# Two relational graph layers with gated edges, then a mixture of experts

A Trainium2 kernel in raw Bass, and a series of changes to it. Each change is traced through the code, then its result is given.

The kernel walks four phases in one step order: SA and SC treat node tiles, SB and SD treat edge tiles of layers one and two, and the expert groups follow. In SA GpSimd turns means and variances into reciprocal deviations, ScalarE normalises, TensorE transposes into `tpb` and multiplies into `outb`, and each operand is split into a high part from ScalarE and a low part from VectorE. In an edge phase rows are gathered by GpSimd, gated, multiplied by the weights of their relation, copied to `msg` by ScalarE and added into `y1` or `z` by an accumulating scatter. Buffers rotate over two or four slots, and hand-overs are counted semaphores whose awaited values are mostly worked out from the step index, either a constant or a register expression inside a loop.

## The inputs

The reference program's inputs, by name, type and shape:

~~~text
x: float32 [10000, 512]
src: int32 [5000]
dst: int32 [5000]
edge_type_2: int32 [5000]
L0_gnn_basis1: float32 [30, 512, 512]
L0_gnn_att1: float32 [2, 30]
L0_gnn_gate_w1: float32 [2, 512, 1]
L0_gnn_root1: float32 [512, 512]
L0_gnn_bias1: float32 [512]
L0_gnn_basis2: float32 [30, 512, 512]
L0_gnn_att2: float32 [2, 30]
L0_gnn_gate_w2: float32 [2, 512, 1]
L0_gnn_root2: float32 [512, 512]
L0_gnn_bias2: float32 [512]
L0_ffn_gate_w: float32 [8, 512]
L0_ffn_gate_b: float32 [8]
L0_ffn_sw1: float32 [2, 64, 512]
L0_ffn_sb1: float32 [2, 64]
L0_ffn_sw2: float32 [2, 512, 64]
L0_ffn_sb2: float32 [2, 512]
L0_ffn_rw1: float32 [8, 64, 512]
L0_ffn_rb1: float32 [8, 64]
L0_ffn_rw2: float32 [8, 512, 64]
L0_ffn_rb2: float32 [8, 512]
~~~

## The kernel

This version passes the check below. Parts that the changes do not touch are left out, as marked.

~~~python
from contextlib import ExitStack
import concourse.bass as bass
from concourse import mybir
F32 = mybir.dt.float32
F32R = mybir.dt.float32r
I32 = mybir.dt.int32
ALU = mybir.AluOpType
ACT = mybir.ActivationFunctionType
AX_X = mybir.AxisListType.X
P = 128
EPS = 1e-5
class Pos:
    def __init__(self, k, i=None, step=0):
        self.k, self.i, self.step = k, i, step
    def __add__(self, n):
        return Pos(self.k + n, self.i, self.step)
    def times(self, a, b=0):
        c = a * self.k + b
        return c if self.i is None else self.i * (a * self.step) + c
    def div(self, n):
        assert self.step % n == 0
        return Pos(self.k // n, self.i, self.step // n)
    def mod(self, n):
        assert self.step % n == 0
        return self.k % n
def wait(eng, sem, value):
    if not isinstance(value, int) or value > 0:
        eng.wait_ge(sem, value)
def gnn_moe_kernel(nc, x, src, dst, etype, basis, att, gate_w, root, bias,
                   moe_gate_wT, moe_gate_b, w1T, sb1, rb1, w2T, sb2, rb2, out):
    N, H = x.shape
    E = src.shape[0]
    KC = H // P
    NB = basis[0].shape[0]
    R = att[0].shape[0]
    NE = rb1.shape[0]
    FH = w1T.shape[1]
    FC = FH // P
    NT = N // P + 1
    TAIL = N - P
    NG = NT // 2
    assert N % P and NT == 2 * NG + 1 and NT % 8 == 7
    ET = (E + R * (P - 1)) // P
    assert ET % 4 == 1
    ER, EC = 125, E // 125
    ISUB = 120 // NB
    BP = NB * ISUB
    CS = P // 4
    TRASH = N
    NQ = N // (4 * P) + 1
    QT = 4
    QLAST = 3
    A0, B0, C0, D0 = 0, NT, NT + ET, 2 * NT + ET
    SA, SB, SC, SD = "A", "B", "C", "D"
    y1 = nc.dram_tensor("y1", (N + P, H), F32, kind="Internal").ap()
    z = nc.dram_tensor("z", (N + P, H), F32, kind="Internal").ap()
    records = nc.dram_tensor("records", (P * ET, 2), I32, kind="Internal").ap()
    src_rows = nc.dram_tensor("src_rows", (ET, P), F32, kind="Internal").ap()
    w_dram = [nc.dram_tensor(f"w_dram{l}", (R * ISUB, P, H), F32, kind="Internal").ap() for l in range(2)]
    ctx = ExitStack()
    with ctx:
# ... lines 62 to 71 left out
        def sb(name, shape, dt=F32):
            return place(name, shape, dt)[0]
# ... lines 74 to 134 left out
        w2l, e4 = place("w2l", [P, FC, H], F32R, at=e3)
        root1h, a1 = place("root1h", [P, KC, H], F32R, at=common)
        root1l, a2 = place("root1l", [P, KC, H], F32R, at=a1)
        basis_t, a3 = place("basis_t", [BP, 2, 4, H], at=a2)
        wevac, a4 = place("wevac", [P, 2, 2, H], at=a3)
# ... lines 140 to 143 left out
        m_at = top[0]
        same = sb("same", [P, ET, P], F32R)
        stage0, s1 = place("stage0", [P, KC, H], at=m_at)
        stage1, s2 = place("stage1", [P, KC, H], at=s1)
# ... lines 148 to 158 left out
        eh, el = sb("eh", [P, 2, H], F32R), sb("el", [P, 2, H], F32R)
        msg = sb("msg", [P, 2, H])
        scratch = sb("scratch", [P, H])
        assert top[0] <= nc.sbuf_usable_end, (top[0], nc.sbuf_usable_end)
        top[0] = late
# ... lines 164 to 180 left out
        rc = sb("rc", [P, QT])
        pr = sb("pr", [P, QT, NE])
        mx8 = sb("mx8", [P, QT, 8])
        topv = sb("topv", [P, QT, 8])
        rest = sb("rest", [P, QT, NE])
        cw = sb("cw", [P, QT, NE])
        cwh = sb("cwh", [P, QT, NE], F32R)
        cw3 = sb("cw3", [P, QT, 3, NR2])
        assert top[0] <= nc.sbuf_usable_end, (top[0], nc.sbuf_usable_end)
        bank = [ctx.enter_context(nc.psum_tensor(f"bank{i}", [P, 512], F32)) for i in range(8)]
        tpb, outb, wb, cnt = bank[0:2], bank[2:4], bank[4:6], bank[6]
        def sem(name):
            return ctx.enter_context(nc.semaphore(name))
        s_edges = sem("edges_loaded")
        s_small = sem("small_loaded")
        s_root = [sem("root1_loaded"), sem("root2_loaded")]
        s_pool = sem("pool_consts")
        s_const = sem("consts_made")
        s_apart = [sem("vector_waited"), sem("gpsimd_waited")]
        s_zero_rows = sem("trash_rows_zeroed")
        s_chain = sem("vector_chain")
        s_rooth = sem("root_hi")
        s_rootl = sem("root_lo")
        s_cnt = sem("relation_counted")
        s_pos = sem("positions_known")
        s_fill = sem("records_filled")
        s_rec = sem("record_scattered")
        s_recl = sem("records_loaded")
        s_slots = sem("slots_unpacked")
        s_srow = sem("src_rows_stored")
        s_srcb = sem("src_rows_broadcast")
        s_same = sem("same_known")
        s_sidx = sem("scatter_rows_known")
        s_xin = [sem(f"tile_pair_loaded{i}") for i in range(4)]
        s_stat = sem("stats_known")
        s_norm = sem("tile_normalised")
        s_tp = sem("transposed")
        s_hi = sem("hi_written")
        s_lo = sem("lo_written")
        s_mm = sem("product_done")
        s_y = sem("y_written")
        s_msg = sem("message_written")
        s_ystore = [sem(f"y_stored{i}") for i in range(2)]
        s_gx = [sem(f"gathered{i}") for i in range(4)]
# ... lines 225 to 240 left out
        s_bn = sem("tile_moments")
        s_ag = sem("tile_mean_and_variance")
        s_rs = sem("pair_rstd")
        s_ebn = sem("edge_moments")
        s_eag = sem("edge_mean_and_variance")
        s_ers = sem("edge_rstd")
        s_ri = sem("record_in_ring")
        s_dup = sem("repeats_counted")
        s_qbn = sem("group_moments")
# ... lines 250 to 265 left out
        s_up = sem("up_done")
        s_ge = sem("gelu_done")
        s_bc = sem("weight_spread")
        s_gs = sem("weighted")
        s_gh = sem("hidden_hi")
        s_gl = sem("hidden_lo")
        s_lg = sem("logits_done")
        s_l2 = sem("logits_shifted")
        s_ex = sem("exp_done")
        s_cw3 = sem("weights_known")
        s_cwt = sem("weights_transposed")
        s_ct = sem("weights_ready")
        s_dn = sem("down_done")
        s_oe = sem("out_written")
        s_ost = [sem(f"out_stored{i}") for i in range(4)]
        def wait_apart(eng, sem, value):
            wait(eng, sem, value)
            if not isinstance(value, int):
                eng.sem_inc(s_apart[0 if eng.engine == mybir.EngineType.DVE else 1], 1)
        def phase_of(S):
            for name, first, count in ((SA, A0, NT), (SB, B0, ET), (SC, C0, NT), (SD, D0, ET)):
                if first <= S < first + count:
                    return name, S - first
            return None, 0
        START = {SA: A0, SB: B0, SC: C0, SD: D0}
        NODES_BEFORE = {SA: 0, SC: NT}
        EDGES_BEFORE = {SB: 0, SD: ET}
        LAYER = {SA: 0, SB: 0, SC: 1, SD: 1}
        class Step:
            def __init__(self, phase, t):
                self.phase, self.t = phase, t
                self.node = phase in (SA, SC)
                self.layer = LAYER[phase]
                self.T = t + START[phase]
                if self.node:
                    self.n = t + NODES_BEFORE[phase]
                    self.g = t.div(2)
# ... lines 303 to 305 left out
        def later(st, ahead):
            if st.t.i is not None:
                return Step(st.phase, st.t + ahead)
            name, k = phase_of(st.T.k + ahead)
            return None if name is None else Step(name, Pos(k))
        def walk(eng, step):
            for phase, count, unroll in ((SA, NT, 8), (SB, ET, 4), (SC, NT, 8), (SD, ET, 4)):
                stop = 2 * CS - 8 if unroll == 8 else (count - 6) // unroll * unroll
                for t in range(unroll):
                    step(Step(phase, Pos(t)))
                with eng.Fori(1, stop // unroll) as i:
                    for k in range(unroll):
                        step(Step(phase, Pos(k, i, unroll)))
                for t in range(stop, count):
                    step(Step(phase, Pos(t)))
        def w_step(st):
            if not st.node or st.t.mod(2) == 0 or (st.t.i is None and st.t.k >= 2 * CS):
                return None
            return st.t.div(2) + CS * st.layer
        def pair_rows(table, g, tiles):
            if tiles == 1:
                return table[TAIL:N, :].rearrange("(p j) d -> p j d", j=1)
            pairs = table[0:2 * P * NG, :].rearrange("(g p j) d -> g p j d", p=P, j=2)
            if g.i is None:
                return pairs[g.k]
            return pairs[bass.ds(g.times(1), 1)].rearrange("g p j d -> p (g j) d")
        def is_tail(st):
            return st.t.i is None and st.t.k == NT - 1
        def walk_groups(eng, group):
            for q in range(4):
                group(Pos(q))
            with eng.Fori(1, NQ // 4 - 1) as i:
                for k in range(4):
                    group(Pos(k, i, 4))
            for q in range(NQ - 4, NQ):
                group(Pos(q))
        def tiles_of(q):
            return QLAST if q.i is None and q.k == NQ - 1 else QT
        def missing(q):
            return q.i is None and q.k >= NQ
        block = ctx.enter_context(nc.Block())
        @block.sync
        def _(sp):
            def load_pair(phase, g):
                gg = g + (NG + 1) * LAYER[phase]
                tiles = 1 if g.i is None and g.k == NG else 2
                table = x if phase == SA else y1
                sp.dma_start(xin[:, gg.mod(4), 0:tiles, :], pair_rows(table, g, tiles)).then_inc(s_xin[gg.mod(4)], 16)
            def load_basis(layer, c):
                rows = basis[layer].rearrange("b (s i) o -> (b s) i o", s=ISUB)
                sl = slice(4 * c.k, 4 * c.k + 4) if c.i is None else bass.ds(c.times(4), 4)
                cg = c + CS * layer
                sp.dma_start(basis_t[:, cg.mod(2), :, :], rows[:, sl, :]).then_inc(s_bin[cg.mod(2)], 16)
            def store_w(layer, u):
                ug = u + CS // 2 * layer
# ... lines 361 to 368 left out
            def step(st):
                if not st.node:
                    if st.phase == SB and st.t.i is None and st.t.k == 0:
                        flush_stores(SA)
                        return
                    if st.phase == SD and st.t.i is None and st.t.k == 0:
                        flush_stores(SC)
                        load_experts()
                    return
                if st.phase == SC and st.t.i is None and st.t.k == 0:
                    sp.wait_ge(s_scat, 16 * ET)
                    for g in range(4):
                        if g == 0:
                            sp.wait_ge(s_norm, NT)
                        load_pair(SC, Pos(g))
                j = st.t.mod(2)
                c = w_step(st)
                if c is not None:
                    if st.t.i is not None or st.t.k < 2 * CS - 4:
                        wait(sp, s_w, c.times(1, 1))
                        load_basis(st.layer, st.t.div(2) + 2)
                    if st.t.mod(4) == 3:
                        store_w(st.layer, st.t.div(4))
                if st.t.i is None and st.t.k == 2 * CS + 1:
                    for i in range(2):
                        sp.wait_ge(s_wst[i], 64 * (CS // 4) * (st.layer + 1))
                    if st.layer:
                        sp.wait_ge(s_mm, C0)
                    sp.dma_start(wrl[:, :, :].bitcast(F32), w_dram[st.layer].rearrange("m i o -> i m o")).then_inc(s_wl, 16)
                if j == 1:
                    more = st.t.i is not None or st.g.k + 4 <= NG
                    if more:
                        if st.phase == SA:
                            wait(sp, s_norm, st.n.times(1, 1))
                        else:
                            wait(sp, s_tp, st.T.times(1, 1))
                        load_pair(st.phase, st.g + 4)
                    if st.t.i is not None or st.t.k > 1:
                        store_pair(st.phase, st.g + (-1))
# ... lines 408 to 417 left out
            def flush_stores(phase):
                for g in range(NG - 1 if NT % 2 else NG, NG + 1):
                    store_pair(phase, Pos(g))
            def load_experts():
                sp.wait_ge(s_mm, D0)
                sp.wait_ge(s_ystore[0], 16 * (NG + 1))
                sp.wait_ge(s_ystore[1], 16 * (NG + 1))
                sp.dma_start(stage_w1[:], w1T.rearrange("(k p) f -> p k f", p=P)).then_inc(s_stw, 16)
                sp.dma_start(stage_w2[:], w2T.rearrange("(c p) d -> p c d", p=P)).then_inc(s_stw, 16)
# ... lines 427 to 438 left out
            sp.dma_start(stage1[:], root[1].rearrange("(k p) o -> p k o", p=P)).then_inc(s_root[1], 16)
            sp.wait_ge(s_const, 1)
            sp.dma_start(records.rearrange("(p t) c -> p t c", p=P), fill_rec[:]).then_inc(s_fill, 16)
            sp.dma_start(y1[N:N + P, :], zeros[:]).then_inc(s_zero_rows, 16)
            sp.dma_start(z[N:N + P, :], zeros[:]).then_inc(s_zero_rows, 16)
# ... lines 444 to 451 left out
            def walk_sp(st):
                if st.phase == SC and st.t.i is None and st.t.k == 0:
                    for c in range(2):
                        load_basis(1, Pos(c))
                step(st)
# ... lines 457 to 464 left out
            def q_tiles(q):
                return QLAST if q.i is None and q.k == NQ - 1 else QT
# ... lines 467 to 483 left out
            def group(q):
                if q.i is not None or q.k > 0:
                    store_group(q + (-1))
                load_group(q + 3)
# ... lines 488 to 492 left out
        def _(pool):
# ... lines 494 to 496 left out
            pool.memset(fill_rec[:], 0).then_inc(s_pool, 1)
            pool.iota(e_iota[:], [[1, EC]], base=0, channel_multiplier=EC,
                      allow_small_or_imprecise_dtypes=True).then_inc(s_pool, 1)
            pool.iota(t_iota[:], [[1, ET + 1]], base=0, channel_multiplier=0,
# ... lines 501 to 507 left out
            pool.affine_select(out=ident[:], in_=ident[:], compare_op=ALU.not_equal, fill=1.0, base=0,
                               pattern=[[-1, P]], channel_multiplier=1).then_inc(s_pool, 1)
            pool.affine_select(out=lower[:], in_=ones[:], compare_op=ALU.is_gt, fill=0.0, base=0,
                               pattern=[[-1, P]], channel_multiplier=1).then_inc(s_pool, 1)
            pool.affine_select(out=before[:], in_=ones[:], compare_op=ALU.is_gt, fill=0.0, base=0,
# ... lines 513 to 521 left out
                               pattern=[[-1, NE], [0, 64]], channel_multiplier=1).then_inc(s_pool, 1)
            pool.wait_ge(s_pool, 16)
            pool.affine_select(out=picks, in_=picks, compare_op=ALU.not_equal, fill=1.0, base=-2 * NR2,
                               pattern=[[-1, NE], [0, 64]], channel_multiplier=1).then_inc(s_pool, 1)
            pool.wait_ge(s_pool, 17)
            pool.tensor_copy(sel[:], picks).then_inc(s_pool, 1)
            pool.wait_ge(s_pool, 18)
            pool.sem_inc(s_const, 1)
            for l in range(2):
                for r in range(R):
                    pool.dma_start(att_c[:, l, r:r + 1],
                                   att[l][r].rearrange("(b a) -> b a", a=1).to_broadcast([NB, ISUB])
                                   .rearrange("b (s a) -> b s a", a=1)).then_inc(s_recl, 16)
            def rstd_of(r, m, mean, var, key, index, done):
                n = r.shape[-1]
                pool.tensor_scalar(r, var, EPS, None, ALU.add).then_inc(key, 1)
                wait(pool, key, index.times(2, 1))
                pool.tensor_tensor(r, r, minus_half[:, 0:n], ALU.pow).then_inc(key, 1)
                wait_apart(pool, key, index.times(2, 2))
                for i in range(n):
                    ins = pool.tensor_scalar(m[:, i:i + 1], mean[:, i:i + 1], r[:, i:i + 1], -1.0, ALU.mult, ALU.mult)
                ins.then_inc(done, 1)
            def pair_rstd(g):
                s, n = g.mod(4), 1 if g.i is None and g.k == NG else 2
                wait_apart(pool, s_ag, g.times(2, n))
                rstd_of(rstd[:, s, 0:n], nmr[:, s, 0:n], mv[:, s, 0:n, 0], mv[:, s, 0:n, 1], s_rs,
                        g, s_stat)
            for g in range(4):
                pair_rstd(Pos(g))
            pool.wait_ge(s_fill, 16)
            pool.wait_ge(s_pos, 1)
            def records_and_rstd(i):
                for k in range(4):
                    pair_rstd(Pos(k + 4, i, 4))
                    for c in (Pos(2 * k, i, 8), Pos(2 * k + 1, i, 8)):
                        s, sl = c.mod(2), slice(c.k, c.k + 1) if i is None else bass.ds(c.times(1), 1)
                        wait(pool, s_rec, c.times(16))
                        pool.tensor_copy(r_pos[:, s:s + 1], e_pos[:, sl])
                        pool.tensor_copy(r_rec[:, s, :], e_rec[:, sl, :].rearrange("p c a -> p (c a)")).then_inc(s_ri, 1)
                        wait_apart(pool, s_ri, c.times(1, 1))
                        pool.indirect_dma_start(out=records, in_=r_rec[:, s, :], in_offset=None,
                                                out_offset=bass.IndirectOffsetOnAxis(ap=r_pos[:, s:s + 1], axis=0))\
                            .then_inc(s_rec, 16)
            records_and_rstd(None)
            with pool.Fori(1, EC // 8) as i:
                records_and_rstd(i)
            pairs_done = 4 + EC // 8 * 4
            pair_rstd(Pos(pairs_done))
            pool.wait_ge(s_rec, 16 * EC)
            rec = fill_rec
            pool.dma_start(rec[:], records.rearrange("(p t) c -> p t c", p=P)).then_inc(s_recl, 16)
            pair_rstd(Pos(pairs_done + 1))
            pool.wait_ge(s_recl, 16 * (2 * R + 1))
            pool.tensor_copy(src_slot[:], rec[:, :, 0]).then_inc(s_slots, 1)
            pool.tensor_copy(dst_slot[:], rec[:, :, 1]).then_inc(s_slots, 1)
            pool.wait_ge(s_slots, 2)
            with nc.allow_non_contiguous_dma(reason="5248 words, once"):
                pool.dma_start(src_rows.rearrange("t p -> p t"), src_slot[:]).then_inc(s_srow, 16)
            for g in range(pairs_done + 2, pairs_done + 4):
                pair_rstd(Pos(g))
            pool.wait_ge(s_srow, 16)
            pool.wait_ge(s_rooth, 2)
            pool.wait_ge(s_rootl, 2)
            pool.dma_start(same[:, :, :].bitcast(F32).rearrange("p t i -> p (t i)"),
                           src_rows.rearrange("(a t) p -> a (t p)", a=1).to_broadcast([P, ET * P])).then_inc(s_srcb, 16)
            def gather(st):
                e = st.e
                wait(pool, s_xn, e.times(1, -3))
                sl = slice(st.t.k, st.t.k + 1) if st.t.i is None else bass.ds(st.t.times(1), 1)
                pool.tensor_copy(gidx[:, e.mod(4):e.mod(4) + 1], dst_slot[:, sl]).then_inc(s_gi, 1)
                wait_apart(pool, s_gi, e.times(1, 1))
                pool.indirect_dma_start(out=gx[:, e.mod(4), :], out_offset=None, in_=x if st.phase == SB else y1,
                                        in_offset=bass.IndirectOffsetOnAxis(ap=gidx[:, e.mod(4):e.mod(4) + 1], axis=0))\
                    .then_inc(s_gx[e.mod(4)], 16)
            def scatter(st):
                e = st.e
                wait(pool, s_scat, e.times(16))
                sl = slice(st.t.k, st.t.k + 1) if st.t.i is None else bass.ds(st.t.times(1), 1)
                pool.tensor_copy(sidx[:, e.mod(2):e.mod(2) + 1], scat_slot[:, sl]).then_inc(s_si, 1)
                wait(pool, s_msg, e.times(1, 1))
                wait_apart(pool, s_si, e.times(1, 1))
                pool.indirect_dma_start(out=y1 if st.phase == SB else z,
                                        out_offset=bass.IndirectOffsetOnAxis(ap=sidx[:, e.mod(2):e.mod(2) + 1], axis=0),
                                        in_=msg[:, e.mod(2), :], in_offset=None, compute_op=ALU.add)\
                    .then_inc(s_scat, 16)
            def edge_rstd(st):
                s = st.e.mod(4)
                wait_apart(pool, s_eag, st.e.times(1, 1))
                rstd_of(erstd[:, s, :], enmr[:, s, :], emv[:, s, 0:1], emv[:, s, 1:2], s_ers,
                        st.e, s_est)
            def edges(phase):
                def one(t):
                    if t.i is not None or 0 <= t.k + 9 < ET:
                        gather(Step(phase, t + 9))
                    if phase == SB and (t.i is not None or 0 <= t.k + 6 < ET):
                        edge_rstd(Step(phase, t + 6))
                    if t.i is None and t.k < 0:
                        return
                    if t.i is None and t.k == 0:
                        if phase == SB:
                            pool.wait_ge(s_sidx, 1)
                            pool.wait_ge(s_zero_rows, 32)
# ... lines 624 to 628 left out
                for t in range(-9, 4):
                    one(Pos(t))
                with pool.Fori(1, (ET - 9) // 4) as i:
                    for k in range(4):
                        one(Pos(k, i, 4))
                for t in range((ET - 9) // 4 * 4, ET):
                    one(Pos(t))
            for g in range(pairs_done + 4, NG + 1):
                pair_rstd(Pos(g))
            edges(SB)
            edges(SD)
            pool.wait_ge(s_scat, 32 * ET)
            def group(q):
                if not missing(q + 3):
                    add_x(q + 3)
                if not missing(q + 2):
                    group_rstd(q + 2)
            def group_rstd(q):
                s, n = q.mod(2), tiles_of(q)
                wait_apart(pool, s_qag, q.times(QT, n))
                rstd_of(qrstd[:, s, 0:n], qnmr[:, s, 0:n], qmv[:, s, 0:n, 0], qmv[:, s, 0:n, 1], s_qrs,
                        q, s_qst)
# ... lines 651 to 662 left out
        def _(act):
# ... lines 664 to 671 left out
            def hi(st):
                wait(act, s_tp, st.T.times(1, 1))
                wait(act, s_mm, st.T.times(1, -1))
                s = st.T.mod(2)
                f = ACT.Relu if st.phase == SC else ACT.Copy
                act.activation(th[:, s, :], tpb[s][:], f).then_inc(s_hi, 1)
            def edge_xn(st):
                s = st.e.mod(4)
                wait(act, s_el, st.e.times(1, -3))
                if st.phase == SB:
                    wait(act, s_est, st.e.times(1, 1))
                    act.activation(xn_e[:, s, :], gx[:, s, :], ACT.Identity, bias=enmr[:, s, :],
# ... lines 684 to 687 left out
            def edge_gated(st):
                s, s2 = st.e.mod(4), st.e.mod(2)
                wait(act, s_gate, st.e.times(1, 1))
                act.activation(gate[:, s:s + 1], logit[:, s:s + 1], ACT.Sigmoid).then_inc(s_sig, 1)
                wait(act, s_sig, st.e.times(1, 1))
                wait(act, s_tp, st.T.times(1, -1))
                act.activation(eh[:, s2, :], xn_e[:, s, :], ACT.Copy, scale=gate[:, s:s + 1]).then_inc(s_eh, 1)
            def message(st):
                wait(act, s_mm, st.T.times(1, 1))
                wait(act, s_scat, st.e.times(16, -16))
                act.activation(msg[:, st.e.mod(2), :], outb[st.T.mod(2)][:], ACT.Copy).then_inc(s_msg, 1)
            def w_evac(c):
                u = c.div(2)
# ... lines 701 to 704 left out
            def w_hi(layer, m):
                act.wait_ge(s_wl, 16 * (layer + 1))
                act.activation(wrh[:, m, :], wrl[:, m, :].bitcast(F32), ACT.Copy).then_inc(s_wh, 1)
            def expert_hi(n):
                act.wait_ge(s_stw, 32)
                if n < FC:
                    o, i = w1h[:].rearrange("p k f -> p (k f)"), stage_w1[:].rearrange("p k f -> p (k f)")
                else:
                    o, i = w2h[:].rearrange("p k f -> p (k f)"), stage_w2[:].rearrange("p k f -> p (k f)")
                m = n % FC
                act.activation(o[:, 512 * m:512 * m + 512], i[:, 512 * m:512 * m + 512], ACT.Copy).then_inc(s_ewh, 1)
            def step(st):
                a1, a2, a4, b1_ = later(st, 1), later(st, 2), later(st, 4), later(st, -1)
                into_c = a1 and a1.phase == SC and st.phase == SB
                if into_c:
                    message(b1_)
                    message(st)
                if a1:
                    hi(a1)
                if a2 and not a2.node:
                    edge_gated(a2)
                if b1_ and not b1_.node and not into_c and not (b1_.phase == SB and st.node):
                    message(b1_)
                c = w_step(st)
                if c is not None:
                    w_evac(c)
                if a2 and a2.phase == SA:
                    norm(a2)
                if a4 and not a4.node:
                    edge_xn(a4)
                if st.t.i is None:
                    if st.phase == SA and st.t.k == 1:
                        act.wait_ge(s_root[1], 16)
                        act.activation(root2h[:], stage1[:], ACT.Copy).then_inc(s_rooth, 1)
                    if st.node and 70 <= st.t.k < 78:
                        w_hi(st.layer, st.t.k - 70)
                    if st.phase == SD and 36 <= st.t.k:
                        expert_hi(2 * (st.t.k - 36))
                        expert_hi(2 * (st.t.k - 36) + 1)
            norm(Step(SA, Pos(0)))
# ... lines 745 to 780 left out
            def q_exp(q):
                n = tiles_of(q)
                wait(act, s_l2, q.times(1, 1))
                act.activation(ex[:, 0:n, :], lg2[:, 0:n, :], ACT.Exp).then_inc(s_ex, 1)
            def q_weights(q):
                n = tiles_of(q) * P
                wait(act, s_cwt, q.times(1, 1))
                act.activation(cwt[:, q.mod(2), 0:n], bank[7][0:3 * NR2, 0:n], ACT.Copy).then_inc(s_ct, 1)
# ... lines 789 to 811 left out
        def _(pe):
            def product(out_ap, hi_t, lo_t, hi_m, lo_m, ks, start=True, stop=True):
                ks = list(ks)
                for k in ks:
                    for a, b in ((hi_t, hi_m), (lo_t, hi_m), (hi_t, lo_m)):
                        first = start and k == ks[0] and a is hi_t and b is hi_m
                        last = stop and k == ks[-1] and b is lo_m
                        ins = pe.matmul(out_ap, a(k), b(k), start=first, stop=last)
                return ins
            pe.wait_ge(s_const, 1)
            pe.wait_ge(s_cnt, 1)
            pe.matmul(cnt[0:ER, 0:1], before[0:ER, 0:ER], e_scan[:, EC - 1:EC], start=True, stop=True)
            pe.matmul(cnt[:, 1:2], ones[0:ER, :], e_scan[:, EC - 1:EC], start=True, stop=True).then_inc(s_cnt, 1)
            def transpose(st):
                s = st.T.mod(2)
                wait(pe, s_lo, st.T.times(1, -1))
                if st.node:
                    if st.phase == SA:
                        wait(pe, s_norm, st.n.times(1, 1))
                        source = xn_a[:, st.t.mod(2), :]
                    else:
                        if st.t.mod(2) == 0:
                            wait(pe, s_xin[st.gg.mod(4)], st.gg.div(4).times(16, 16))
                        source = xin[:, st.gg.mod(4), st.t.mod(2), :]
                    for k in range(KC):
                        ins = pe.transpose(tpb[s][:, k * P:(k + 1) * P], source[:, k * P:(k + 1) * P], ident[:])
                    ins.then_inc(s_tp, 1)
                else:
                    if st.phase == SB and st.t.i is None and st.t.k == 0:
                        pe.wait_ge(s_same, ET)
                    wait(pe, s_el, st.e.times(1, 1))
                    s2 = st.e.mod(2)
                    m = same[:, st.t.k, :] if st.t.i is None else same[:, bass.ds(st.t.times(1), 1), :].rearrange("p t i -> p (t i)")
                    for k in range(KC):
                        pe.matmul(tpb[s][:, k * P:(k + 1) * P], eh[:, s2, k * P:(k + 1) * P], m, start=True, stop=False)
                        ins = pe.matmul(tpb[s][:, k * P:(k + 1) * P], el[:, s2, k * P:(k + 1) * P], m, start=False, stop=True)
                    ins.then_inc(s_tp, 1)
            def multiply(st):
                s = st.T.mod(2)
                wait(pe, s_lo, st.T.times(1, 1))
                before2 = later(st, -2)
                if before2:
                    if before2.node:
                        wait(pe, s_y, before2.n.times(1, 1))
                    else:
                        wait(pe, s_msg, before2.e.times(1, 1))
                if st.node:
                    rh, rl = (root1h, root1l) if st.layer == 0 else (root2h, root2l)
                    ins = product(outb[s][:], lambda k: th[:, s, k * P:(k + 1) * P], lambda k: tl[:, s, k * P:(k + 1) * P],
                                  lambda k: rh[:, k, :], lambda k: rl[:, k, :], range(KC))
                else:
                    sl = slice(st.t.k, st.t.k + 1) if st.t.i is None else bass.ds(st.t.times(1), 1)
                    r = pe.value_load(rel[0:1, sl], min_val=0, max_val=R - 1)
                    def w(t):
                        return lambda k: t[:, bass.ds(r * ISUB + k, 1), :].rearrange("p m o -> p (m o)")
                    ins = product(outb[s][:], lambda k: th[:, s, k * P:(k + 1) * P], lambda k: tl[:, s, k * P:(k + 1) * P],
                                  w(wrh), w(wrl), range(KC))
                ins.then_inc(s_mm, 1)
            def w_rows(c, layer):
                wait(pe, s_bin[c.mod(2)], c.div(2).times(16, 16))
                wait(pe, s_wv, c.times(1, -1))
                for j in range(4):
                    ins = pe.matmul(wb[c.mod(2)][32 * j:32 * j + 32, :], att_block[layer][:], basis_t[:, c.mod(2), j, :],
                                    start=True, stop=True, tile_position=(0, 32 * j))
                ins.then_inc(s_w, 1)
            def step(st):
                a1 = later(st, 1)
                into_c = a1 and a1.phase == SC and st.phase == SB
                if a1 and not into_c:
                    transpose(a1)
                if st.t.i is None and st.t.k == 0:
                    if st.phase == SA:
                        pe.wait_ge(s_rootl, 1)
                    if st.phase == SB:
                        pe.wait_ge(s_wlo, R * ISUB)
                    if st.phase == SC:
                        pe.wait_ge(s_rootl, 2)
                    if st.phase == SD:
                        pe.wait_ge(s_wlo, 2 * R * ISUB)
                multiply(st)
                if into_c:
                    transpose(a1)
                c = w_step(st)
                if c is not None:
                    w_rows(c, st.layer)
            transpose(Step(SA, Pos(0)))
            walk(pe, step)
            pe.wait_ge(s_scat, 32 * ET)
            pe.wait_ge(s_ewl, 2 * FC)
            pe.wait_ge(s_qs, 1)
            def q_transpose(q, k):
                n = tiles_of(q)
                if k == 0:
                    wait(pe, s_qn, q.times(QT, n))
                wait(pe, s_qtl, q.times(KC, k - 1))
                for j in range(n):
                    ins = pe.transpose(tpb[k % 2][:, j * P:(j + 1) * P], tn[:, j, k * P:(k + 1) * P], ident[:])
                ins.then_inc(s_qtp, 1)
            def up(q, c):
                n = tiles_of(q) * P
# ... lines 912 to 971 left out
        def _(dve):
            chained = [0]
            def link(ins):
                chained[0] += 1
                ins.then_inc(s_chain, 1)
                dve.wait_ge(s_chain, chained[0])
            dve.wait_ge(s_edges, 48)
            dve.wait_ge(s_const, 1)
            link(dve.tensor_scalar(e_zero[:], e_type[:], 0, None, ALU.is_equal))
            dve.tensor_tensor_scan(e_scan[:], ones[0:ER, 0:EC], e_zero[:], 0.0, ALU.mult, ALU.add).then_inc(s_cnt, 1)
            dve.tensor_copy(e_rec[:, :, 0], e_src[:])
            link(dve.tensor_copy(e_rec[:, :, 1], e_dst[:]))
# ... lines 984 to 1011 left out
            def pair_stats(st):
# ... lines 1013 to 1017 left out
                if j == n - 1:
                    wait_apart(dve, s_bn, st.n.times(1, 1))
                    for i in range(n):
                        dve.bn_aggr(mv[:, par, i, :], bn[:, par, i, :]).then_inc(s_ag, 1)
            def lo(st):
                wait(dve, s_hi, st.T.times(1, 1))
                s = st.T.mod(2)
                if st.phase == SC:
                    ins = dve.scalar_tensor_tensor(out=tl[:, s, :], in0=tpb[s][:], scalar=0.0, in1=th[:, s, :].bitcast(F32),
                                                   op0=ALU.max, op1=ALU.subtract)
# ... lines 1028 to 1045 left out
            def edge_gate(st):
                s = st.e.mod(4)
                sl = slice(st.t.k, st.t.k + 1) if st.t.i is None else bass.ds(st.t.times(1), 1)
                r = dve.value_load(rel[0:1, sl], min_val=0, max_val=R - 1)
                wait(dve, s_xn, st.e.times(1, 1))
                wait(dve, s_gate, st.e.times(1))
                dve.scalar_tensor_tensor(out=scratch[:], in0=xn_e[:, s, :], scalar=1.0,
                                         in1=gatew[st.layer][:, bass.ds(r, 1), :].rearrange("p r d -> p (r d)"),
                                         op0=ALU.mult, op1=ALU.mult, accum_out=logit[:, s:s + 1]).then_inc(s_gate, 1)
            def edge_lo(st):
                s, s2 = st.e.mod(4), st.e.mod(2)
                wait(dve, s_eh, st.e.times(1, 1))
                dve.scalar_tensor_tensor(out=el[:, s2, :], in0=xn_e[:, s, :], scalar=gate[:, s:s + 1],
                                         in1=eh[:, s2, :].bitcast(F32), op0=ALU.mult, op1=ALU.subtract).then_inc(s_el, 1)
            def w_lo(layer, m):
                dve.wait_ge(s_wh, R * ISUB * layer + m + 1)
                dve.tensor_tensor(wrl[:, m, :], wrl[:, m, :].bitcast(F32), wrh[:, m, :].bitcast(F32),
                                  ALU.subtract).then_inc(s_wlo, 1)
            def expert_lo(n):
                dve.wait_ge(s_ewh, n + 1)
                if n < FC:
                    o, i, h = w1l, stage_w1, w1h
                else:
                    o, i, h = w2l, stage_w2, w2h
                m = slice(512 * (n % FC), 512 * (n % FC) + 512)
                o, i, h = (t[:].rearrange("p k f -> p (k f)")[:, m] for t in (o, i, h))
                dve.tensor_tensor(o, i, h.bitcast(F32), ALU.subtract).then_inc(s_ewl, 1)
            def find_repeats(first, count):
                last = min(first + count, ET)
                for t in range(first, last):
                    dve.tensor_scalar(same[:, t, :], same[:, t, :].bitcast(F32), src_slot[:, t:t + 1], None,
                                      ALU.is_equal).then_inc(s_same, 1)
                dve.wait_ge(s_same, last)
                wait(dve, s_dup, first)
                for t in range(first, last):
                    dve.scalar_tensor_tensor(out=msg[:, 1, (t - first) * P:(t - first + 1) * P], in0=same[:, t, :].bitcast(F32), scalar=1.0, in1=lower[:],
                                             op0=ALU.mult, op1=ALU.mult, accum_out=dups[:, t:t + 1]).then_inc(s_dup, 1)
            def scatter_rows():
                dve.wait_ge(s_dup, ET)
                link(dve.tensor_scalar(keep[:], dups[:], 0.5, None, ALU.is_lt))
                link(dve.tensor_scalar(dups[:], src_slot[:], trash_f[:, 0:1], None, ALU.subtract))
                link(dve.tensor_tensor(dups[:], dups[:], keep[:], ALU.mult))
                dve.tensor_scalar(scat_slot[:], dups[:], trash_f[:, 0:1], None, ALU.add).then_inc(s_sidx, 1)
            def step(st):
                a1, a2, a3, a6, b1_ = (later(st, n) for n in (1, 2, 3, 6, -1))
                if a1:
                    lo(a1)
                if a2 and not a2.node:
                    edge_lo(a2)
                if b1_ and b1_.node:
                    y_out(b1_)
                if a3 and not a3.node:
                    edge_gate(a3)
                if a6 and a6.phase == SA:
                    pair_stats(a6)
                if a6 and a6.phase == SB:
                    edge_stats(a6)
                if st.t.i is None:
                    if st.phase == SA and st.t.k == 1:
                        dve.wait_ge(s_rooth, 2)
                        dve.tensor_tensor(root2l[:], stage1[:], root2h[:].bitcast(F32), ALU.subtract).then_inc(s_rootl, 1)
                    if st.phase == SA and st.t.k == 64:
                        dve.wait_ge(s_srcb, 16)
                    if st.phase == SA and 64 <= st.t.k < 78:
                        find_repeats(3 * (st.t.k - 64), 3)
                    if st.phase == SA and st.t.k == 78:
                        scatter_rows()
                    if st.node and 70 <= st.t.k < 78:
                        w_lo(st.layer, st.t.k - 70)
                    if st.phase == SD and 36 <= st.t.k:
                        expert_lo(2 * (st.t.k - 36))
                        expert_lo(2 * (st.t.k - 36) + 1)
# ... lines 1118 to 1151 left out
            def q_lo(q, k):
                n, s = tiles_of(q) * P, q.mod(2)
                wait(dve, s_qth, q.times(KC, k + 1))
                dve.tensor_tensor(ttl[:, s, k, 0:n], tpb[k % 2][:, 0:n], tth[:, s, k, 0:n].bitcast(F32),
                                  ALU.subtract).then_inc(s_qtl, 1)
# ... lines 1157 to 1162 left out
            def g_lo(q, c):
                n = tiles_of(q) * P
                wait(dve, s_gh, q.times(FC, c + 1))
                source = gel[:, (5 * q.k) % 2, 0:n] if c == 0 else gsc[:, (c - 1) % 2, 0:n]
                dve.tensor_tensor(gtl[:, c, 0:n], source, gth[:, c, 0:n].bitcast(F32), ALU.subtract).then_inc(s_gl, 1)
            def steps(q, total):
                done = [0]
                def chain(ins, last=False):
                    done[0] += 1
                    ins.then_inc(s_rt, 1)
                    wait_apart(dve, s_rt, q.times(total, done[0]))
                return chain, done
            ROUTER = 13
# ... lines 1176 to 1206 left out
            def q_out(q, j):
                wait(dve, s_dn, q.times(QT, j + 1))
                zt = zr[:, q.mod(4), j, :]
                dve.tensor_tensor(zt, wb[j % 2][:], zt, ALU.add).then_inc(s_oe, 1)
# ... lines 1211 to 1239 left out
def kernel(**inputs):
# ... lines 1241 to 1255 left out
    for name, a in laid.items():
        a = _np.ascontiguousarray(a)
        arrays["in_" + name] = a
        ap[name] = nc.dram_tensor("in_" + name, a.shape, _mybir.dt.from_np(a.dtype), kind="ExternalInput").ap()
    out = nc.dram_tensor("out", f["x"].shape, _mybir.dt.from_np(f["x"].dtype), kind="ExternalOutput").ap()
# ... lines 1261 to 1268 left out
~~~

## The check

Each version is built for the chip and then run in the instruction-level simulator with its race detector on. The run must end, and the outputs must be finite and agree with the reference within bounds. A version can fail by a data race (a PSUM bank conflict among them), a semaphore race, a deadlock, NaN or inf, wrong values, a read of memory that it has not written, or a refusal by the build. The simulator fills memory that was never written with NaN and refuses most reads of bytes that still belong to an earlier tile.

## Change 1, to the kernel above

~~~diff
--- before.py
+++ after.py
@@ -197,13 +197,13 @@
         s_pool = sem("pool_consts")
         s_const = sem("consts_made")
         s_apart = [sem("vector_waited"), sem("gpsimd_waited")]
+        s_fill = sem("records_filled")
         s_zero_rows = sem("trash_rows_zeroed")
         s_chain = sem("vector_chain")
         s_rooth = sem("root_hi")
         s_rootl = sem("root_lo")
         s_cnt = sem("relation_counted")
         s_pos = sem("positions_known")
-        s_fill = sem("records_filled")
         s_rec = sem("record_scattered")
         s_recl = sem("records_loaded")
         s_slots = sem("slots_unpacked")
@@ -550,21 +550,19 @@
                 pair_rstd(Pos(g))
             pool.wait_ge(s_fill, 16)
             pool.wait_ge(s_pos, 1)
-            def records_and_rstd(i):
+            with pool.Fori(0, EC // 8) as i:
                 for k in range(4):
                     pair_rstd(Pos(k + 4, i, 4))
                     for c in (Pos(2 * k, i, 8), Pos(2 * k + 1, i, 8)):
-                        s, sl = c.mod(2), slice(c.k, c.k + 1) if i is None else bass.ds(c.times(1), 1)
+                        s = c.mod(2)
                         wait(pool, s_rec, c.times(16))
-                        pool.tensor_copy(r_pos[:, s:s + 1], e_pos[:, sl])
-                        pool.tensor_copy(r_rec[:, s, :], e_rec[:, sl, :].rearrange("p c a -> p (c a)")).then_inc(s_ri, 1)
+                        pool.tensor_copy(r_pos[:, s:s + 1], e_pos[:, bass.ds(c.times(1), 1)])
+                        pool.tensor_copy(r_rec[:, s, :], e_rec[:, bass.ds(c.times(1), 1), :].rearrange("p c a -> p (c a)"))\
+                            .then_inc(s_ri, 1)
                         wait_apart(pool, s_ri, c.times(1, 1))
                         pool.indirect_dma_start(out=records, in_=r_rec[:, s, :], in_offset=None,
                                                 out_offset=bass.IndirectOffsetOnAxis(ap=r_pos[:, s:s + 1], axis=0))\
                             .then_inc(s_rec, 16)
-            records_and_rstd(None)
-            with pool.Fori(1, EC // 8) as i:
-                records_and_rstd(i)
             pairs_done = 4 + EC // 8 * 4
             pair_rstd(Pos(pairs_done))
             pool.wait_ge(s_rec, 16 * EC)
~~~

The peeled first call of `records_and_rstd` and the `pool.Fori(1, EC // 8)` loop become one `pool.Fori(0, EC // 8)` loop, and `s_fill` is declared earlier. Two things are to be checked: whether the register-valued waits in `pair_rstd` and on `s_rec` and `s_ri` hold the right counts at `i` = 0, and whether each `r_pos` and `r_rec` slot is rewritten only after the scatter that reads it has finished.

`Pos(k + 4, i, 4)` is pair 4i + k + 4, so `g.times(2, n)` asks `s_ag` for 8i + 2k + 10. At `i` = 0 and k = 0 that is 10, two `bn_aggr` for each of pairs 0 to 4. Pairs 0 to 3 left `s_rs` at 8, and pair 4 waits for 9 after its `tensor_scalar` and 10 after its `pow`. Column c waits for `s_rec` at 16c, which is 0 for the first column and met at once, and for `s_ri` at c + 1. These are the constants of the peeled call, so the counts are right.

The slot is `c.mod(2)`. Before column c is copied, c scatters have been issued and 16c needs all 16 counts of each, so the reader of that slot has finished. `s_ri` is raised by the `r_rec` copy only. The Trainium skill (TensorE: Matmul & The Clock Gate) calls GPSIMD strict FIFO per Q7 core, so that completion also covers the `r_pos` copy. `EC // 8` trips of eight scatters keep the total, and declaring `s_fill` earlier alters no wait.

Verdict: it passes the check.

Result: the version passed the check.

## Change 2, on top of change 1

~~~diff
--- before.py
+++ after.py
@@ -550,7 +550,7 @@
                 pair_rstd(Pos(g))
             pool.wait_ge(s_fill, 16)
             pool.wait_ge(s_pos, 1)
-            with pool.Fori(0, EC // 8) as i:
+            def records_and_rstd(i):
                 for k in range(4):
                     pair_rstd(Pos(k + 4, i, 4))
                     for c in (Pos(2 * k, i, 8), Pos(2 * k + 1, i, 8)):
~~~

The line `with pool.Fori(0, EC // 8) as i:` becomes `def records_and_rstd(i):`, with the body and the lines after it unchanged. Two things are to be checked: whether `s_stat` is still raised for every pair that a later normalisation waits on, and whether the scatters into `records` that bring `s_rec` to `16 * EC` are issued before `pool.wait_ge(s_rec, 16 * EC)`.

`s_stat` is raised once per `pair_rstd` call, as `done` in `rstd_of`. The calls for pairs 0 to 3 leave it at 4. No line calls `records_and_rstd`, so GpSimd goes on to `pair_rstd(Pos(pairs_done))`, which waits for `s_ag` at 2 * `pairs_done` + 2. `pairs_done` is at least 8, so that is 18 or more.

ScalarE in SA step 6 calls `hi` for tile 7 and then `norm` for tile 8, the first tile of pair 4, which needs a fifth count of `s_stat`. It parks there, before `hi` of tile 8. VectorE in step 6 has taken `pair_stats` up to tile 12, so `s_ag` is 12. In step 7 its `lo(a1)` waits for `s_hi` at 9, which only `hi` of tile 8 gives. ScalarE waits for GpSimd, GpSimd for VectorE, VectorE for ScalarE: the circle is closed.

The scatters sit in the same uncalled body, so `pool.wait_ge(s_rec, 16 * EC)` could never be met either. It stands behind the `pair_rstd` call where GpSimd is already parked.

Verdict: it deadlocks.

Result: the version deadlocked.

~~~text
DeadlockException: Deadlock detected!
simulate(): machine quiescent with 18 timeline(s) still parked — deadlock:
  Core 0: ACT waits for PL, PL waits for DVE, DVE waits for ACT.
  The program has branches, so an instruction said to be still to come may never run.
  Core 0: ACT is stuck at I-2082 (EventSemaphore, just before kernel.py:668): stats_known (Sem126) is 4 and must be >= 5. PL I-962 (Tenso
~~~

## Change 3, on top of change 1

~~~diff
--- before.py
+++ after.py
@@ -721,7 +721,7 @@
                     hi(a1)
                 if a2 and not a2.node:
                     edge_gated(a2)
-                if b1_ and not b1_.node and not into_c and not (b1_.phase == SB and st.node):
+                if b1_ and not b1_.node:
                     message(b1_)
                 c = w_step(st)
                 if c is not None:
~~~

The ScalarE `step` now calls `message(b1_)` whenever the previous step is an edge step, without the `into_c` and SB-to-node conditions. Two things are to be checked: whether `s_msg` rises exactly once per edge, so that its counts match `st.e` in `scatter` and `multiply`, and whether every `message` reads `outb` and writes `msg` while no other engine is using those slots.

`src_rows` holds 5248 words, so `ET` is 41. At the last SB step the `into_c` branch calls `message(b1_)` and `message(st)` for edges 39 and 40, which brings `s_msg` to 41, one per edge. `hi(a1)` follows. The new condition then calls `message(b1_)` for edge 39 again, and the first SC step repeats edge 40, so `s_msg` reaches 43.

Edge 39 is step `C0` - 2 and the first SC tile is step `C0`, so both use the same `outb` buffer. TensorE's `multiply` of that tile waits for `s_lo` at `C0` + 1, which follows from `hi(a1)`, and for `s_msg` at `ET` - 1, which the first message of edge 39 gave. The second one is issued behind `hi(a1)`, so neither wait covers its read. By the Trainium skill (PSUM — Partial Sum Buffer) two engines on one bank and quadrant collide, reads included.

The two surplus counts would also let `scatter` of the first SD edge pass its `s_msg` wait early. SD comes after all of SC, so the bank conflict is met first.

Verdict: it fails with a data race.

Result: the version failed with a data race.

~~~text
PsumBankConflict: PSUM bank conflict (core 0): PE WRITE(bank2) and the earlier Activation READ(bank2) both use PSUM bank 2, partitions 0-31, and nothing orders them: the earlier instruction is Activation instruction #407 and engine PE is only synchronized with Activation instructions through #406. Two engines may not access one 2048-byte PSUM bank within the same 32-partition quadrant at the same time, reads included and whether or not their bytes overlap (here partitions 0-127 on Activation and 0-127 on PE): the bank is one single-ported RAM per partition and the hardware does not arbitrate. On trn2 the NEFF runs to completion and NRT reports TRAINIUM_NC_ERROR_TYPE_PSUM_COLLISION (NRT_EXEC_COMPLETED_WITH_ERR, code 1004), a colliding read can return corrupted data and a colliding Activation or DVE write is mostly dropped; measured for every pairing of a PE write, an Activation read or write and a DVE read or write in one block, clean across quadrants and across banks. Order the two with a semaphore wait, or put them on different banks. (neuron-cc's scheduler fences such pairs, in a pass concourse does not run; Tile serializes the accesses to each PSUM bank.)
[cut]
~~~

## Change 4, on top of change 1

~~~diff
--- before.py
+++ after.py
@@ -874,8 +874,7 @@
                 ins.then_inc(s_w, 1)
             def step(st):
                 a1 = later(st, 1)
-                into_c = a1 and a1.phase == SC and st.phase == SB
-                if a1 and not into_c:
+                if a1:
                     transpose(a1)
                 if st.t.i is None and st.t.k == 0:
                     if st.phase == SA:
@@ -887,8 +886,6 @@
                     if st.phase == SD:
                         pe.wait_ge(s_wlo, 2 * R * ISUB)
                 multiply(st)
-                if into_c:
-                    transpose(a1)
                 c = w_step(st)
                 if c is not None:
                     w_rows(c, st.layer)
~~~

The TensorE `step` now calls `transpose(a1)` before `multiply(st)` at every step, including the last step of SB. Two things are to be checked: whether the `s_xin` wait in the first SC `transpose` can be met before the last SB `multiply` is issued, and whether the order of `s_tp` and `s_mm` at that boundary suits the `into_c` branch of the ScalarE `step`.

At the last SB step `a1` is the first SC tile, and its `transpose` waits on `s_xin` for a pair of `y1`. SP issues that load in the SC branch of its `step`, behind `sp.wait_ge(s_scat, 16 * ET)`. With `ET` = 41 (5248 words in `src_rows`) that is 656, all 41 SB scatters. The scatter of edge 40 waits for `s_msg` at 41, and `message` of edge 40 waits for `s_mm` at `C0`. Only `multiply(st)` of this step raises `s_mm` to `C0`, and it now stands behind the `transpose` in TensorE's stream.

The circle is closed: TensorE waits for SP's load, SP for GpSimd's last scatter, GpSimd for ScalarE's message, ScalarE for TensorE's product. `s_scat` can reach 640 and no more.

At the second place, the `into_c` branch of ScalarE calls `message(st)` before `hi(a1)`, so it takes `s_mm` first and `s_tp` second, while TensorE would now give them the other way round. ScalarE parks in `message(st)`, and no engine can move.

Verdict: it deadlocks.

Result: the version deadlocked.

~~~text
DeadlockException: Deadlock detected!
simulate(): machine quiescent with 16 timeline(s) still parked — deadlock:
  Core 0: ACT waits for PE, PE waits for SP, SP waits for PL, PL waits for ACT.
  The program has branches, so an instruction said to be still to come may never run.
  Core 0: ACT is stuck at I-2858 (EventSemaphore, just before kernel.py:696): product_done (Sem131) is 119 and must be >= 120. PE I-6227 (Matmult, kernel.py:817) would add 1, but comes 27 instructions after I-6161, where PE is stuck; 56 more instructions would add to it.
  Core 0: PE is stuck at I-6161 (Matmult, kernel.py:835): tile_pair_loaded0 (Sem122) is 160 and must be >= 176. SP I-466 (DMACopy, kernel.py:353) would add 16, bu
~~~

## Change 5, on top of change 1

~~~diff
--- before.py
+++ after.py
@@ -196,7 +196,6 @@
         s_root = [sem("root1_loaded"), sem("root2_loaded")]
         s_pool = sem("pool_consts")
         s_const = sem("consts_made")
-        s_apart = [sem("vector_waited"), sem("gpsimd_waited")]
         s_fill = sem("records_filled")
         s_zero_rows = sem("trash_rows_zeroed")
         s_chain = sem("vector_chain")
@@ -281,7 +280,7 @@
         def wait_apart(eng, sem, value):
             wait(eng, sem, value)
             if not isinstance(value, int):
-                eng.sem_inc(s_apart[0 if eng.engine == mybir.EngineType.DVE else 1], 1)
+                eng.wait_ge(s_const, 1)
         def phase_of(S):
             for name, first, count in ((SA, A0, NT), (SB, B0, ET), (SC, C0, NT), (SD, D0, ET)):
                 if first <= S < first + count:
~~~

The two `s_apart` semaphores are removed, and `wait_apart` follows a register-valued wait with `eng.wait_ge(s_const, 1)` instead of a `sem_inc`. Two things are to be checked: whether `s_const` has reached 1 and stays there at every such call on VectorE and GpSimd, and whether the register-valued wait and the instruction after the added wait still build and stay in order.

`pool.sem_inc(s_const, 1)` stands behind `pool.wait_ge(s_pool, 18)` in GpSimd's setup, ahead of the first `pair_rstd` and so of every `wait_apart` printed for that engine. VectorE has `dve.wait_ge(s_const, 1)` near the top of its block, before its tile statistics. No printed line lowers or resets `s_const`. The added wait therefore finds 1 on every trip of every loop and passes at once.

`wait_apart` still calls `wait(eng, sem, value)` first, so the register-valued wait keeps its value and place. The added line is a constant wait of the form that VectorE already uses on `s_const`. A register-valued wait followed by another wait also stands in `hi`, with `s_tp` and then `s_mm` inside the loops. The next instruction is behind both in one stream: the gather still starts only when `s_gi` has reached its edge plus one. The removed `sem_inc` raised only `s_apart`, and no printed wait names that semaphore, so no ordering went with it. Integer values add nothing, before or after.

Verdict: it passes the check.

Result: the version passed the check.
